# A change to a kernel

A Trainium2 kernel in raw Bass. Each change is traced through the code before it is run; then its result is given, and at the end why.

## The kernel

This version passes the check below. Parts that the changes do not touch are left out, as marked.

~~~python
from contextlib import ExitStack
import concourse.bass as bass
from concourse import mybir
F32 = mybir.dt.float32
F32R = mybir.dt.float32r
BF16 = mybir.dt.bfloat16
F16 = mybir.dt.float16
I32 = mybir.dt.int32
U32 = mybir.dt.uint32
ALU = mybir.AluOpType
ACT = mybir.ActivationFunctionType
AX = mybir.AxisListType
P = 128
PI = 3.1415925
class Step:
    def __init__(self, i, off, unroll):
        self.i, self.off, self.unroll = i, off, unroll
    def __add__(self, k):
        return Step(self.i, self.off + k, self.unroll)
    @property
    def n(self):
        return self.off if isinstance(self.i, int) else self.i * self.unroll + self.off
    def slot(self, ring):
        return self.off % ring
    def turn(self, ring):
        here = self.off // ring
        return here if isinstance(self.i, int) else self.i * (self.unroll // ring) + here
# ... lines 28 to 30 left out
class Links:
    def __init__(self, eng, sem, before):
        self.eng, self.sem, self.before, self.n = eng, sem, before, 0
# ... lines 34 to 39 left out
    def chain(self, instruction):
        self.after(self(instruction))
def audio_tower(nc, x, W, b, g1, b1, g2, b2, W_in, W_out, A_theta, B_real, B_imag, C_real, C_imag,
                norm_w, w_cls, route_bias, w_gate_up, w_down, out):
    BATCH, TIME, FEAT = x.shape
    DIN, D = W.shape
    TIN = DIN // FEAT
    NPATCH = TIME // TIN
    T = BATCH * NPATCH
    R = P
    TILES = -(-T // R)
    RLAST = T - (TILES - 1) * R
    KX = DIN // P
    KD = D // P
    NS = W_in.shape[0]
    KS = NS // P
    DS = A_theta.shape[2]
    NE2 = w_cls.shape[0]
    E = w_gate_up.shape[0]
    I = w_down.shape[1]
# ... lines 60 to 65 left out
    EG = P // HI
    GROUPS = E // EG
    SCALE = 1.5
    ROW = D + E
    RING = 8
    WRING = 4
    x_rows = x[:, 0:NPATCH * TIN, :].rearrange("b (n t) f -> b n (t f)", t=TIN)
# ... lines 73 to 77 left out
    with ctx:
        def sb(name, shape, dt=F32):
            return ctx.enter_context(nc.sbuf_tensor(name, shape, dt))
        def sem(name):
            return ctx.enter_context(nc.semaphore(name))
        bank = [ctx.enter_context(nc.psum_tensor(f"bank{i}", [P, 512], F32)) for i in range(8)]
        p_xT = [bank[0], bank[1]]
        p_tok, p_xnT, p_attn, p_xfT, p_logits, p_table = bank[2:8]
        p_pos = p_logits[:, NE2:NE2 + E]
        p_woT = [p_logits, p_table]
        p_m = [p_attn, p_xfT]
        p_gu, p_xeT, p_y, p_actT = [bank[0], bank[1]], [bank[2], bank[3]], [bank[4], bank[6]], [bank[5], bank[7]]
        ident = sb("ident", [P, P])
        before = sb("before", [P, P], BF16)
# ... lines 92 to 100 left out
        w_hi, w_lo = sb("w_hi", [P, KX, D], F32R), sb("w_lo", [P, KX, D], F32R)
        g1_col, b1_col = sb("g1_col", [P, KX]), sb("b1_col", [P, KX])
        g2_all, b2_all, nw_all = sb("g2_all", [P, D]), sb("b2_all", [P, D]), sb("nw_all", [P, D])
        b_rows, state_rows = sb("b_rows", [P, D], F32R), sb("state_rows", [P, D], F32R)
        halves = sb("halves", [P, P], F32R)
        rb_all = sb("rb_all", [P, NE2])
        w_clsT = sb("w_clsT", [P, KD, NE2])
        m_hi, m_lo = sb("m_hi", [P, KD, D], F32R), sb("m_lo", [P, KD, D], F32R)
        turns = sb("turns", [P, KS, DS], I32)
        gain = sb("gain", [P, KS])
        rest = sb("rest", [P, KS])
        minus_half = sb("minus_half", [P, 1])
        ring = sb("ring", [P, WRING, (KD + KI) * D])
        wgu = [ring[:, r, 0:KD * D].rearrange("p (k n) -> p k n", k=KD) for r in range(WRING)]
        wdn = [ring[:, r, KD * D:(KD + KI) * D].rearrange("p (k n) -> p k n", k=KI) for r in range(WRING)]
        flat = ring[:, :, :].rearrange("p r n -> p (r n)")
# ... lines 117 to 123 stand in the diff
        ones_f = small[:, 4 * D:4 * D + P]
        theta, s_br, s_bi, s_cr, s_ci, s_t1, s_t2, s_cos, s_sin = (
            small[:, 4 * D + P + n * KS * DS:4 * D + P + (n + 1) * KS * DS].rearrange("p (k s) -> p k s", k=KS) for n in range(9))
        xt = [sb(f"xt{u}", [P, DIN]) for u in range(2)]
        x1 = [sb(f"x1_{u}", [P, DIN]) for u in range(2)]
        xT = [sb(f"xT{u}", [P, KX, R], F32R) for u in range(2)]
# ... lines 130 to 139 left out
        hx = [sb(f"hx{u}", [P, D]) for u in range(2)]
        xnT = [sb(f"xnT{u}", [P, KD, R], F32R) for u in range(2)]
        attn_sq, attn_n = sb("attn_sq", [P, D]), sb("attn_n", [P, D])
        mean_sq = sb("mean_sq", [P, 1])
        h2 = [sb(f"h2_{u}", [P, D]) for u in range(2)]
# ... lines 145 to 150 stand in the diff
        mask = [sb(f"mask{u}", [P, NE2], BF16) for u in range(2)]
        mask_sum = [sb(f"mask_sum{u}", [P, E], BF16) for u in range(2)]
        wsel = sb("wsel", [P, NE2])
# ... lines 154 to 175 left out
        def pieces(tile, k, n, at=0):
# ... lines 177 to 179 left out
        xeT_lo = [pieces(xT_lo[:, :, :], KD, P, u * KD * P) for u in range(2)]
        actT = [pieces(xnT[u][:, :, :], KI, P) for u in range(2)]
        actT_lo = [pieces(xnT_lo[:, :, :], KI, P, u * KI * P) for u in range(2)]
        wgu_hi, wgu_lo = ([pieces(w[:, :, :], KD, D), m[:, :, :]] for w, m in ((w_hi, m_hi), (w_lo, m_lo)))
        wdn_hi, wdn_lo = ([pieces(w[:, :, :], KI, D, (KD + u * KI) * D) for u in range(2)] for w in (w_hi, w_lo))
# ... lines 185 to 191 stand in the diff
        state_loaded, w_in_loaded, w_out_loaded = sem("state_loaded"), sem("w_in_loaded"), sem("w_out_loaded")
        w_cls_loaded = sem("w_cls_loaded")
        h2_stored = [sem(f"h2_stored{u}") for u in range(2)]
# ... lines 195 to 198 left out
        made, consts_made, zeros_made = sem("made"), sem("consts_made"), sem("zeros_made")
        setup_links, angles_ready, sincos_ready = sem("setup_links"), sem("angles_ready"), sem("sincos_ready")
        w_in_scaled, rest_ready, part_links = sem("w_in_scaled"), sem("rest_ready"), sem("part_links")
        w_clsT_done, w_clsT_copied = sem("w_clsT_done"), sem("w_clsT_copied")
        w_outT_done, w_outT_copied = sem("w_outT_done"), sem("w_outT_copied")
        m_done, m_hi_ready, m_lo_ready, state_done, state_ready = sem("m_done"), sem("m_hi_ready"), sem("m_lo_ready"), sem("state_done"), sem("state_ready")
        stats_x_links, x_normed, x_transposed, xT_copied = sem("stats_x_links"), sem("x_normed"), sem("x_transposed"), sem("xT_copied")
        xT_lo_ready, xnT_lo_ready = sem("xT_lo_ready"), sem("xnT_lo_ready")
        tok_done, tok_read, ln_h_links, h_ready, xn_ready = sem("tok_done"), sem("tok_read"), sem("ln_h_links"), sem("h_ready"), sem("xn_ready")
# ... lines 208 to 236 left out
        def tile_steps(eng, body, between=None, lag=LAG):
# ... lines 238 to 262 left out
        def over_steps(eng, body, count, extra=1, finish=None):
            with eng.Fori(0, E // RING) as i:
                with eng.If(i * RING < count + extra):
                    for r in range(RING):
# ... lines 267 to 269 left out
                        stand(eng)
            if finish:
                with eng.If(count > E - 1):
                    finish(Step(0, 2 * E - 1, RING))
        def over_count(eng):
# ... lines 275 to 294 stand in the diff
                last = isinstance(t.i, int) and t.off == TILES - 1
                rows = RLAST if last else R
                sp.wait_ge(ready, t.n + 1)
                sp.dma_start(dram[bass.ds(t.n * R, rows), :], sbuf[t.slot(2)][0:rows, :])\
                    .then_inc(stored[t.slot(2)], 16)
            def load_expert(b, e):
                wait(sp, wgu_lo_ready, (b.n - WRING + 1) * 2)
                wait(sp, wdn_lo_ready, b.n - WRING + 1)
                r = b.slot(WRING)
                sp.dma_start(wgu[r], w_gate_up[bass.ds(e, 1)].rearrange("o (k p) n -> p (o k) n", p=P))\
# ... lines 305 to 323 stand in the diff
            def step(s):
                if s.off >= 2:
                    load_x(s)
                store(h2, acc_d, s + -5, h2_ready, h2_stored)
                if has(s + -6):
# ... lines 329 to 335 stand in the diff
                    load_expert(Step(0, s.off - 4, RING), s.off - 4)
            for s in range(TILES + LAG_IO):
                step(Step(0, s, 2))
            sp.wait_ge(tbl_ready, 1)
            sp.dma_start(tbl_d.rearrange("(g p l) -> p g l", g=GROUPS, l=LO), tbl_part[:, :, :]).then_inc(tbl_stored, 16)
            sp.wait_ge(tbl_stored, 16)
            sp.dma_start(tbl_rows, tbl_d.rearrange("(r s) -> r s", s=P)).then_inc(tbl_loaded, 16)
# ... lines 343 to 348 left out
            sp.wait_ge(list_ready, 1)
            over_steps(sp, lambda b_, j: load_expert(b_, over_expert(sp, j)), over_count(sp), 0)
            sp.wait_ge(all_added, 1)
            sp.dma_start(out_d, acc_d[0:T, :]).then_inc(out_stored, 16)
            sp.wait_ge(out_stored, 16)
        @block.gpsimd
        def _(pool):
# ... lines 356 to 366 left out
            pool.iota(iota_lo[:, :, :, :], pattern=[[0, GROUPS], [1, LO], [0, EG]], base=0, channel_multiplier=0, **fits).then_inc(made, 1)
            pool.iota(iota_hi1[:, :, :, :], pattern=[[0, GROUPS], [0, EG], [1, HI]], base=1, channel_multiplier=0, **fits).then_inc(made, 1)
# ... lines 369 to 374 left out
            pool.memset(ones_f, 1.0).then_inc(made, 1)
            pool.wait_ge(made, 15)
            pool.memset(small[NE2:P, 3 * D:4 * D], 0.0).then_inc(made, 1)
            pool.wait_ge(made, 16)
            pool.iota(over_list[:, 0:1], pattern=[[0, 1]], base=E - 1, channel_multiplier=0)
            pool.memset(zero_row, 0.0).then_inc(zeros_made, 1)
            pool.sem_inc(consts_made, 1)
            def move_numbers(t):
# ... lines 383 to 386 left out
                pool.tensor_scalar(token_id[:, :], token_id[:, :], float(R), None, ALU.add).then_inc(numbers_moved, 1)
            def rstd(t, sem_, ready, variance, eps, with_eps, rs, done, mean=None, minus_mean=None, used=None, one_more=None):
# ... lines 389 to 391 left out
                pool.wait_ge(ready, t.n + 1)
# ... lines 393 to 399 left out
                else:
                    links.chain(power)
                    stand(pool)
                    if one_more is not None:
                        links(pool.tensor_scalar(one_more[0:R, :], rs[0:R, :], 1.0, None, ALU.add))
                    pool.tensor_scalar(minus_mean[0:R, :], mean[0:R, :], rs[0:R, :], -1.0, ALU.mult, ALU.mult).then_inc(done, 1)
# ... lines 406 to 421 stand in the diff
            def gather(b_, rows_of):
                r = b_.slot(RING)
                wait(pool, y_ready, b_.n - RING + 1)
# ... lines 425 to 427 left out
            def add_rows(b_, rows_of, n):
# ... lines 429 to 431 left out
                pool.indirect_dma_start(acc_d, bass.IndirectOffsetOnAxis(ap=rows_of[0:n, :], axis=0),
                                        y[b_.slot(YRING)][0:n, :], None, bounds_check=T + P - 1, oob_is_err=True,
                                        compute_op=ALU.add).then_inc(scattered, 16)
# ... lines 435 to 445 left out
            for u in range(2):
                pool.wait_ge(xf_stored[u], 16 * ((TILES - u + 1) // 2))
                pool.wait_ge(h2_stored[u], 16 * ((TILES - u + 1) // 2))
# ... lines 449 to 452 left out
            count = over_count(pool)
# ... lines 454 to 485 left out
        def _(act_e):
            def copy_xT(t):
                if not has(t):
                    return
                u = t.slot(2)
                act_e.wait_ge(x_transposed, t.n + 1)
                wait(act_e, tok_done, t.n - 1)
                half = KX // 2
                for k in range(2):
                    act_e.copy(xT[u][:, k * half:(k + 1) * half, :],
                               p_xT[k][:, 0:half * R].rearrange("p (k r) -> p k r", r=R)).then_inc(xT_copied, 1)
# ... lines 497 to 514 left out
            def normalise(t, used, ready, out_, in_, rs, nm, done, stored=None):
                if not has(t):
                    return
                act_e.wait_ge(ready, t.n + 1)
                wait(act_e, used, t.n - 1)
                if stored:
                    wait(act_e, stored[t.slot(2)], t.turn(2) * 16)
                act_e.activation(out_, in_, ACT.Identity, bias=nm[0:R, :], scale=rs[0:R, :]).then_inc(done, 1)
            def norm_x(t):
                u = t.slot(2)
                normalise(t, x_transposed, rs_x_ready, x1[u][0:R, :], xt[u][0:R, :], rs_x, nm_x, x_normed)
            def norm_h(t):
# ... lines 527 to 537 left out
            def number_tokens(t):
                if not has(t):
                    return
                u = t.slot(2)
                act_e.wait_ge(hot_ready, t.n + 1)
                wait(act_e, numbers_moved, t.n)
# ... lines 544 to 564 stand in the diff
                act_e.activation(s_sin, s_t2, ACT.Sin).then_inc(sincos_ready, 1)
# ... lines 566 to 586 stand in the diff
                act_e.wait_ge(wgu_loaded[w], b_.turn(WRING) * 16 + 16)
                wait(act_e, gu_done, b_.n - 1)
                for k in range(2):
                    act_e.copy(wgu_hi[u][:, k * half:(k + 1) * half, :], wgu[w][:, k * half:(k + 1) * half, :]).then_inc(wgu_hi_ready, 1)
            def split_down(b_):
                u, w = b_.slot(2), b_.slot(WRING)
                act_e.wait_ge(wdn_loaded[w], b_.turn(WRING) * 16 + 16)
                wait(act_e, down_done, b_.n - 1)
                act_e.copy(wdn_hi[u], wdn[w]).then_inc(wdn_hi_ready, 1)
            def copy_xeT(b_):
# ... lines 597 to 599 left out
                act_e.copy(xeT[u], p_xeT[u][:, :].rearrange("p (k s) -> p k s", k=KD)).then_inc(xeT_copied, 1)
# ... lines 601 to 610 left out
            def weigh(b_, e):
# ... lines 612 to 614 left out
                act_e.activation(y[b_.slot(YRING)], p_y[u][:, :], ACT.Copy, scale=xe[b_.slot(RING)][:, bass.ds(e + D, 1)]).then_inc(y_ready, 1)
            act_e.wait_ge(tok_done, TILES)
            act_e.wait_ge(attn_done, TILES)
# ... lines 618 to 621 left out
            count = over_count(act_e)
# ... lines 623 to 649 left out
        def _(dve):
            def stats_x(t):
                if not has(t):
                    return
# ... lines 654 to 660 stand in the diff
                if not has(t):
                    return
                dve.wait_ge(stats_x_links, t.n * 2 + 2)
                wait(dve, rs_x_ready, t.n)
                stand(dve)
                dve.bn_aggr(mv_x[0:R, :], st_x[0:R, :, :].rearrange("p a b -> p (a b)")).then_inc(var_x_ready, 1)
            def low_x(t, k):
                if not has(t):
                    return
                dve.wait_ge(xT_copied, t.n * 2 + k + 1)
                wait(dve, tok_done, t.n)
                half = KX // 2
                dve.tensor_tensor(xT_lo[:, k * half:(k + 1) * half, :], p_xT[k][:, 0:half * R].rearrange("p (k r) -> p k r", r=R),
                                  xT[t.slot(2)][:, k * half:(k + 1) * half, :], ALU.subtract).then_inc(xT_lo_ready, 1)
            def low_xn(t):
# ... lines 676 to 679 left out
                dve.tensor_tensor(xnT_lo[:, :, :], p_xnT[:, 0:KD * R].rearrange("p (k r) -> p k r", r=R),
                                  xnT[t.slot(2)][:, :, :], ALU.subtract).then_inc(xnT_lo_ready, 1)
            class NormH:
                def __init__(self, t):
                    self.t, self.u, self.links = t, t.slot(2), Links(dve, ln_h_links, t.n * 2)
                def stats(self):
                    dve.wait_ge(tok_done, self.t.n + 1)
                    self.links(dve.bn_stats(st_t[0:R, :], p_tok[0:R, :]))
                def aggregate(self):
                    self.links.after(1)
                    stand(dve)
                    dve.bn_aggr(mv_t[0:R, :], st_t[0:R, :]).then_inc(var_t_ready, 1)
                def centre(self):
                    dve.wait_ge(var_t_ready, self.t.n + 1)
                    dve.scalar_tensor_tensor(hc[0:R, :], p_tok[0:R, :], mv_t[0:R, 0:1], g2_all[0:R, :], ALU.subtract, ALU.mult).then_inc(tok_read, 1)
                def scale(self):
                    dve.wait_ge(rs_t_ready, self.t.n + 1)
                    dve.wait_ge(tok_read, self.t.n + 1)
                    wait(dve, hx_ready, self.t.n - 1)
                    dve.scalar_tensor_tensor(h[self.u][0:R, :], hc[0:R, :], rs_t[0:R, :], b2_all[0:R, :], ALU.mult, ALU.add).then_inc(h_ready, 1)
                def stats_of_h(self):
                    dve.wait_ge(h_ready, self.t.n + 1)
                    wait(dve, var_h_ready, self.t.n)
                    self.links(dve.bn_stats(st_h[0:R, :], h[self.u][0:R, :]))
                def aggregate_h(self):
                    self.links.after(2)
                    wait(dve, rs_h_ready, self.t.n)
                    stand(dve)
                    dve.bn_aggr(mv_h[0:R, :], st_h[0:R, :]).then_inc(var_h_ready, 1)
            class NormO:
                def __init__(self, t):
                    self.t, self.u, self.links = t, t.slot(2), Links(dve, ln_o_links, t.n)
                def scale(self):
                    dve.wait_ge(rs_a_ready, self.t.n + 1)
                    wait(dve, h2_ready, self.t.n)
                    dve.scalar_tensor_tensor(attn_n[0:R, :], p_attn[0:R, :], rs_a[0:R, :], nw_all[0:R, :], ALU.mult, ALU.mult).then_inc(attn_read, 1)
                def add(self):
# ... lines 717 to 721 left out
                def stats(self):
                    dve.wait_ge(h2_ready, self.t.n + 1)
                    wait(dve, var_o_ready, self.t.n)
                    self.links(dve.bn_stats(st_o[0:R, :], h2[self.u][0:R, :]))
                def aggregate(self):
                    self.links.after(1)
                    wait(dve, rs_o_ready, self.t.n)
                    stand(dve)
                    dve.bn_aggr(mv_o[0:R, :], st_o[0:R, :]).then_inc(var_o_ready, 1)
            class Route:
# ... lines 732 to 778 left out
                def write(self):
                    self.links.after(11)
                    wait(dve, xf_stored[self.u], self.t.turn(2) * 16)
                    dve.tensor_scalar(xf[self.u][0:R, D:ROW], wsel[0:R, 0:E], wfac[0:R, :], SCALE, ALU.mult, ALU.mult).then_inc(wts_ready, 1)
            class Slots:
# ... lines 784 to 800 left out
                def hot_low(self):
                    self.links.after(4)
                    wait(dve, table_done, self.t.n - 1)
                    wait(dve, id_ready, self.t.n - 1)
                    self.hot(hot_lo, iota_lo, lo, 2, [R, GROUPS, LO, EG])
# ... lines 806 to 820 stand in the diff
                    route.invert()
                    route.bias()
                if norm_o:
                    norm_o.add()
                if route:
                    route.best()
                if route:
                    route.strike()
# ... lines 829 to 836 stand in the diff
                    route.invert_total()
                if norm_o:
                    norm_o.stats()
                if norm_h:
                    norm_h.aggregate()
# ... lines 842 to 861 left out
                if norm_h:
                    norm_h.stats_of_h()
                if route:
                    slots.hot_low()
                if norm_h:
# ... lines 867 to 917 stand in the diff
                links.chain(dve.scalar_tensor_tensor(s_t1, s_cos, 0.0, s_t1, ALU.mult, ALU.add))
                links.chain(dve.tensor_tensor(s_t2, s_t2, s_cr, ALU.mult))
# ... lines 920 to 940 stand in the diff
            links.chain(dve.tensor_scalar(many[:, :], p_tok[0:1, 0:E], float(FEW), None, ALU.is_gt))
            links.chain(dve.tensor_scalar(over[:, :], p_tok[0:1, 0:E], float(P), None, ALU.is_gt))
            links.chain(dve.tensor_tensor_scan(over_sum[:, :], ones_e[:, :], over[:, :], 0.0, ALU.mult, ALU.add))
            links.chain(dve.tensor_tensor(over_rank[:, :], over_sum[:, :], over[:, :], ALU.mult))
            links.chain(dve.tensor_copy(over_list[:, E + RING + 1:E + RING + 2], over_sum[:, E - 1:E]))
            dve.wait_ge(table_done, TILES)
            links.chain(dve.tensor_tensor(tmp_tbl.rearrange("p (a e) -> p a e", e=EG), p_table[:, :].rearrange("p (a e) -> p a e", e=EG),
                                    same_expert[:, :].unsqueeze(1).to_broadcast([P, GROUPS * LO, EG]), ALU.mult))
            dve.tensor_reduce(tbl_part[:, :, :], tmp_tbl.rearrange("p (g l e) -> p g l e", g=GROUPS, e=EG),
                              AX.X, ALU.add).then_inc(tbl_ready, 1)
# ... lines 951 to 959 left out
            dve.scalar_tensor_tensor(slot_row[:, :], p_logits[:, 0:E * HALVES], -1.0, unused, ALU.add, ALU.add).then_inc(slots_ready, 1)
            dve.sem_inc(list_ready, 1)
            def gate_times_up(b_):
# ... lines 963 to 965 left out
                dve.tensor_tensor(act[u], silu[u], p_gu[u][:, I:2 * I], ALU.mult).then_inc(act_ready, 1)
            def low_gate_up(b_, k):
                u, w, half = b_.slot(2), b_.slot(WRING), slice(k * KD // 2, (k + 1) * KD // 2)
                dve.wait_ge(wgu_hi_ready, b_.n * 2 + k + 1)
                dve.tensor_tensor(wgu_lo[u][:, half, :], wgu[w][:, half, :], wgu_hi[u][:, half, :], ALU.subtract).then_inc(wgu_lo_ready, 1)
            def low_down(b_):
                u, w = b_.slot(2), b_.slot(WRING)
                dve.wait_ge(wdn_hi_ready, b_.n + 1)
                dve.tensor_tensor(wdn_lo[u], wdn[w], wdn_hi[u], ALU.subtract).then_inc(wdn_lo_ready, 1)
# ... lines 975 to 982 left out
            first = Step(0, 0, RING)
# ... lines 984 to 986 left out
            count = over_count(dve)
# ... lines 988 to 1009 left out
        def _(pe):
            def transpose_x(t):
# ... lines 1012 to 1017 left out
                for k in range(KX):
                    last = pe.transpose(p_xT[k // half][:, (k % half) * R:(k % half + 1) * R],
                                        x1[t.slot(2)][0:R, k:DIN:KX], ident[0:R, 0:R])
                last.then_inc(x_transposed, 1)
            def transpose_d(t, ready, source, psum, copied, done):
                if not has(t):
                    return
                pe.wait_ge(ready, t.n + 1)
                for each in copied:
                    wait(pe, each, t.n)
                for k in range(KD):
                    last = pe.transpose(psum[:, k * R:(k + 1) * R], source[t.slot(2)][0:R, k * P:(k + 1) * P], ident[0:R, 0:R])
                last.then_inc(done, 1)
            def embed(t, first, last_):
# ... lines 1032 to 1034 left out
                for n in range(first, last_):
# ... lines 1036 to 1039 left out
                    if start_up and part < 2:
                        pe.wait_ge((w_hi_ready, w_lo_ready)[part], k + 1)
# ... lines 1042 to 1045 left out
            def add_bias(t):
                if not has(t):
                    return
                pe.matmul(p_tok[:, :], halves[:, :], b_rows[:, :], start=False, stop=True).then_inc(tok_done, 1)
            def mix(t):
                if not has(t):
                    return
                u = t.slot(2)
                pe.wait_ge(xnT_copied, t.n + 1)
                wait(pe, attn_read, t.n)
                if isinstance(t.i, int) and t.off == 0:
                    pe.wait_ge(m_lo_ready, KD)
                pe.matmul(p_attn[:, :], halves[:, :], state_rows[:, :], start=True, stop=False)
                for part in range(3):
                    if part == 2:
                        pe.wait_ge(xnT_lo_ready, t.n + 1)
                    for k in range(KD):
                        last = pe.matmul(p_attn[:, :], (xnT_lo if part == 2 else xnT[u])[:, k, :], (m_lo if part == 1 else m_hi)[:, k, :],
                                         start=False, stop=(part == 2 and k == KD - 1))
                last.then_inc(attn_done, 1)
            def logits(t):
# ... lines 1067 to 1070 left out
                for k in range(KD):
                    last = pe.matmul(p_logits[0:R, 0:NE2], xfT[t.slot(2)][:, k, :], w_clsT[:, k, :], start=(k == 0), stop=(k == KD - 1))
                last.then_inc(logits_done, 1)
            def positions(t):
                if not has(t):
                    return
                first = isinstance(t.i, int) and t.off == 0
                pe.wait_ge(mask_ready, t.n + 1)
                last = pe.matmul(p_pos[0:R, :], before[0:R, 0:R], mask[t.slot(2)][0:R, 0:E], start=True, stop=first)
                if not first:
                    last = pe.matmul(p_pos[0:R, :], ones[0:R, 0:R], mask_sum[1 - t.slot(2)][0:R, :], start=False, stop=True)
                last.then_inc(pos_done, 1)
            def table(t):
# ... lines 1084 to 1086 left out
                rows, u = RLAST if final else R, t.slot(2)
                pe.wait_ge(id_ready, t.n + 1)
                for g in range(GROUPS):
                    last = pe.matmul(p_table[:, g * P:(g + 1) * P], hot_hi[u][0:rows, g, :, :].rearrange("p l e -> p (l e)"),
                                     id_lo[u][0:rows, g, :, :].rearrange("p l e -> p (l e)"),
                                     start=False, stop=final, skip_group_check=True)
                last.then_inc(table_done, 1)
            def step(s):
                embed(s, 0, KX)
                if has(s + -4):
                    pe.wait_ge(pos_read, (s + -4).n + 1)
                logits(s + -3)
# ... lines 1099 to 1104 stand in the diff
                table(s + -4)
                mix(s + -1)
                transpose_d(s + -2, xf_ready, xf, p_xfT, (xfT_copied,), xf_transposed)
            def set_up():
                pe.wait_ge(w_cls_loaded, 16)
                for k in range(KD):
                    last = pe.transpose(p_logits[:, k * NE2:(k + 1) * NE2], w_cls_sb[:, k * P:(k + 1) * P], ident[0:NE2, 0:NE2])
                last.then_inc(w_clsT_done, 1)
                pe.wait_ge(w_out_loaded, 16)
                for k in range(KS):
                    if k == 0:
                        pe.wait_ge(w_clsT_copied, 1)
                    if k >= 2:
                        pe.wait_ge(w_outT_copied, k - 1)
# ... lines 1119 to 1144 stand in the diff
            last_u = (TILES - 1) % 2
            pe.matmul(p_tok[0:32, 0:E], ones[0:R, 0:32], mask_sum[1 - last_u][0:R, :], start=True, stop=False)
            pe.matmul(p_tok[0:32, 0:E], ones[0:RLAST, 0:32], mask[last_u][0:RLAST, 0:E], start=False, stop=True).then_inc(count_done, 1)
            pe.wait_ge(tbl_loaded, 16)
            pe.transpose(p_logits[:, 0:E * HALVES], tbl_rows, ident[0:E * HALVES, 0:E * HALVES]).then_inc(tbl_transposed, 1)
            def transpose_xe(b_):
                u, r = b_.slot(2), b_.slot(RING)
                pe.wait_ge(gathered[r], b_.turn(RING) * 16 + 16)
                wait(pe, xeT_lo_ready, b_.n - 1)
                for k in range(KD):
                    last = pe.transpose(p_xeT[u][:, k * P:(k + 1) * P], xe[r][:, k * P:(k + 1) * P], ident[:, :])
                last.then_inc(xe_transposed, 1)
            def gate_up(b_):
# ... lines 1158 to 1160 left out
                for part in range(3):
                    if part == 1:
                        pe.wait_ge(xeT_lo_ready, b_.n + 1)
                    for k in range(KD):
                        if part == 0 and k % (KD // 2) == 0:
                            pe.wait_ge(wgu_hi_ready, b_.n * 2 + k // (KD // 2) + 1)
                        if part == 2 and k == 0:
                            pe.wait_ge(wgu_lo_ready, b_.n * 2 + 2)
                        last = pe.matmul(p_gu[u][:, :], (xeT_lo if part == 1 else xeT)[u][:, k, :], (wgu_lo if part == 2 else wgu_hi)[u][:, k, :],
                                         start=(part == 0 and k == 0), stop=(part == 2 and k == KD - 1))
                last.then_inc(gu_done, 1)
            def transpose_act(b_):
# ... lines 1173 to 1175 left out
                for k in range(KI):
                    last = pe.transpose(p_actT[u][:, k * P:(k + 1) * P], act[u][:, k * P:(k + 1) * P], ident[:, :])
                last.then_inc(act_transposed, 1)
            def down(b_):
# ... lines 1180 to 1183 left out
                for part in range(3):
# ... lines 1185 to 1188 left out
                    for k in range(KI):
                        last = pe.matmul(p_y[u][:, :], (actT_lo if part == 1 else actT)[u][:, k, :], (wdn_lo if part == 2 else wdn_hi)[u][:, k, :],
# ... lines 1191 to 1194 left out
            count = over_count(pe)
# ... lines 1196 to 1233 left out
~~~

## The check

Each version is built for the chip and then run in the instruction-level simulator with its race detector on. The run must end, and the outputs must be finite and agree with the reference within bounds. A version can fail by a data race, a semaphore race, a deadlock, NaN or inf, wrong values, a read of memory that it has not written, or a refusal by the build. The simulator fills memory that was never written with NaN and refuses most reads of bytes that still belong to an earlier tile.

## Change 1, to the kernel above

~~~diff
--- before.py
+++ after.py
@@ -117,7 +117,6 @@
         w_in_sb = flat[:, 0:KS * D].rearrange("p (k n) -> p k n", k=KS)
         w_out_sb = flat[:, KS * D:2 * KS * D].rearrange("p (m k) -> p m k", m=KD)
         w_outT = flat[:, 2 * KS * D:3 * KS * D].rearrange("p (k n) -> p k n", k=KS)
-        w_raw = flat[:, 2 * KS * D:(2 * KS + KX) * D].rearrange("p (k n) -> p k n", k=KX)
         small = sb("small", [P, 4 * D + P + 9 * KS * DS])
         b1_part, rest_part, b_all = (small[:, n * D:(n + 1) * D] for n in range(3))
         w_cls_sb = small[0:NE2, 3 * D:4 * D]
@@ -145,6 +144,8 @@
         zero_row = h2[1][:, :]
         xf = [sb(f"xf{u}", [P, ROW]) for u in range(2)]
         xfT = [sb(f"xfT{u}", [P, KD, R]) for u in range(2)]
+        w_raw = [hx[0], hx[1], attn_sq, attn_n] + [z[:, :, :].rearrange("p k r -> p (k r)") for z in xfT] + [z[:, 0:D] for z in xf]
+        w_raw = [z[:, :] for z in w_raw]
         exinv, nmax, ex, exsum = sb("exinv", [P, 1]), sb("nmax", [P, 1]), sb("ex", [P, NE2]), sb("exsum", [P, 1])
         ranked, others = sb("ranked", [P, NE2]), sb("others", [P, NE2])
         top8 = sb("top8", [P, 8])
@@ -185,7 +186,9 @@
         YRING = 4
         y = [z[:, 0:D] for z in (xt[0], xt[1], x1[0], x1[1])]
         x_loaded = [sem(f"x_loaded{u}") for u in range(2)]
-        ln1_loaded, w_tok_loaded, rows_loaded = sem("ln1_loaded"), sem("w_tok_loaded"), sem("rows_loaded")
+        g1_loaded, b1_loaded, rows_loaded = sem("g1_loaded"), sem("b1_loaded"), sem("rows_loaded")
+        PAIRS = KX // 2
+        w_tok_loaded = [sem(f"w_tok_loaded{k}") for k in range(PAIRS)]
         w_hi_ready, w_lo_ready = sem("w_hi_ready"), sem("w_lo_ready")
         halves_ready = sem("halves_ready")
         b1_part_ready, b1_done, b_ready = sem("b1_part_ready"), sem("b1_done"), sem("b_ready")
@@ -275,20 +278,29 @@
             return eng.value_load(over_list[0:1, E + RING + 1:E + RING + 2], min_val=0, max_val=E)
         def over_expert(eng, j):
             return eng.value_load(over_list[0:1, bass.ds(j.n + 1, 1)], min_val=0, max_val=E - 1)
+        PIECES = 12
+        def x_pieces(n):
+            first, rows = n * R, (RLAST if n == TILES - 1 else R)
+            cuts = [0] + [r for r in range(1, rows) if (first + r) % NPATCH == 0] + [rows]
+            pieces = []
+            for a, z in zip(cuts, cuts[1:]):
+                pieces += [(a, min(a + 16, z))] + ([(a + 16, z)] if z - a > 16 else [])
+            while len(pieces) < PIECES:
+                k = max(range(len(pieces)), key=lambda i: pieces[i][1] - pieces[i][0])
+                a, z = pieces[k]
+                pieces[k:k + 1] = [(a, (a + z) // 2), ((a + z) // 2, z)]
+            return pieces
+        def load_pieces(eng, t, first, last):
+            for a, z in x_pieces(t.n)[first:last]:
+                batch, patch = divmod(t.n * R + a, NPATCH)
+                eng.dma_start(xt[t.slot(2)][a:z, :], x_rows[batch:batch + 1, patch:patch + z - a, :]).then_inc(x_loaded[t.slot(2)], 16)
         @block.sync
         def _(sp):
             def load_x(t):
                 if not has(t):
                     return
                 wait(sp, x_normed, t.n - 1)
-                first, rows = t.n * R, (RLAST if t.n == TILES - 1 else R)
-                cuts = [n for n in range(1, rows) if (first + n) % NPATCH == 0]
-                cuts = [cuts[0], cuts[-1]]
-                for a, z in zip([0] + cuts, cuts + [rows]):
-                    batch, patch = divmod(first + a, NPATCH)
-                    batches = max(1, (z - a) // NPATCH)
-                    sp.dma_start(xt[t.slot(2)][a:z, :],
-                                 x_rows[batch:batch + batches, patch:patch + (z - a) // batches, :]).then_inc(x_loaded[t.slot(2)], 16)
+                load_pieces(sp, t, 0, PIECES)
             def store(sbuf, dram, t, ready, stored):
                 if not has(t):
                     return
@@ -305,19 +317,15 @@
                     .then_inc(wgu_loaded[r], 16)
                 sp.dma_start(wdn[r], w_down[bass.ds(e, 1)].rearrange("o (k p) n -> p (o k) n", p=P))\
                     .then_inc(wdn_loaded[r], 16)
-            load_x(Step(0, 0, 2))
-            for column, vector in ((g1_col, g1), (b1_col, b1)):
-                sp.dma_start(column[:, :], vector.rearrange("(p k) -> p k", k=KX)).then_inc(ln1_loaded, 16)
+            load_pieces(sp, Step(0, 0, 2), 0, PIECES // 2)
+            sp.dma_start(g1_col[:, :], g1.rearrange("(p k) -> p k", k=KX)).then_inc(g1_loaded, 16)
             load_x(Step(0, 1, 2))
-            sp.dma_start(w_raw, W.rearrange("(p k) n -> p k n", k=KX)).then_inc(w_tok_loaded, 16)
             for tile, source in ((theta, A_theta), (s_br, B_real), (s_bi, B_imag), (s_cr, C_real), (s_ci, C_imag)):
                 sp.dma_start(tile, source.rearrange("c d s -> (c d) s").rearrange("(p k) s -> p k s", k=KS))\
                     .then_inc(state_loaded, 16)
+            sp.dma_start(b1_col[:, :], b1.rearrange("(p k) -> p k", k=KX)).then_inc(b1_loaded, 16)
             sp.dma_start(w_cls_sb, w_cls).then_inc(w_cls_loaded, 16)
-            sp.dma_start(w_out_sb, W_out.rearrange("(m p) k -> p m k", p=P)).then_inc(w_out_loaded, 16)
-            sp.dma_start(b_all[:, :], b.partition_broadcast(P)).then_inc(rows_loaded, 16)
-            sp.dma_start(w_in_sb, W_in.rearrange("(p k) n -> p k n", k=KS)).then_inc(w_in_loaded, 16)
-            for row, vector in ((g2_all, g2), (b2_all, b2), (nw_all, norm_w), (rb_all, route_bias)):
+            for row, vector in ((b_all, b), (g2_all, g2), (b2_all, b2), (nw_all, norm_w), (rb_all, route_bias)):
                 sp.dma_start(row[:, :], vector.partition_broadcast(P)).then_inc(rows_loaded, 16)
             sp.wait_ge(zeros_made, 1)
             sp.dma_start(acc_d[T:T + P, :], zero_row).then_inc(spare_stored, 16)
@@ -329,7 +337,6 @@
                     sp.wait_ge(xf_ready, (s + -6).n + 1)
                 store(xf, xf_d, s + -6, wts_ready, xf_stored)
                 if s.off == 4:
-                    sp.wait_ge(b1_done, 1)
                     sp.wait_ge(m_done, KD)
                     sp.wait_ge(state_done, 1)
                 if 0 <= s.off - 4 < WRING:
@@ -406,16 +413,12 @@
             def rstd_x(t):
                 rstd(t, x_links, var_x_ready, mv_x[:, 1:2], 1e-6, ve_x, rs_x, rs_x_ready, mv_x[:, 0:1], nm_x, x_normed)
             def step(s):
-                first = isinstance(s.i, int) and s.off == 0
                 rstd(s + -2, a_links, sq_done, mean_sq, 1.1920928955078125e-07, ve_a, rs_a, rs_a_ready)
-                if not first:
-                    rstd_x(s + 2)
+                rstd_x(s + 2)
                 move_numbers(s + -4)
                 rstd(s, t_links, var_t_ready, mv_t[:, 1:2], 1e-6, ve_t, rs_t, rs_t_ready)
                 rstd(s + -2, o_links, var_o_ready, mv_o[:, 1:2], 1e-5, ve_o, rs_o, rs_o_ready, mv_o[:, 0:1], nm_o, xf_ready)
                 rstd(s, h_links, var_h_ready, mv_h[:, 1:2], 1e-5, ve_h, rs_h, rs_h_ready, mv_h[:, 0:1], nm_h, hx_ready, rs1_h)
-                if first:
-                    rstd_x(s + 2)
             rstd_x(Step(0, 0, 2))
             rstd_x(Step(0, 1, 2))
             tile_steps(pool, step)
@@ -544,21 +547,20 @@
                 wait(act_e, table_done, t.n - 1)
                 act_e.activation(id_lo[u][0:R, :, :, :], hot_lo[u][0:R, :, :, :], ACT.Copy, scale=token_id[0:R, :]).then_inc(id_ready, 1)
             def step(s):
-                first = isinstance(s.i, int) and s.off == 0
+                if isinstance(s.i, int) and s.off == 0:
+                    copy_xT(s + 1)
+                    set_up()
+                    return
                 square(s + -2)
                 number_tokens(s + -4)
                 exp(s + -3)
                 norm_h(s + -1)
-                if not first:
-                    norm_x(s + 2)
+                norm_x(s + 2)
                 copy_T(s + -1, xn_transposed, p_xnT, xnT, attn_done, xnT_copied)
                 copy_xT(s + 1)
                 add_hx(s + -1)
                 norm_o(s + -2)
                 copy_T(s + -2, xf_transposed, p_xfT, xfT, logits_done, xfT_copied)
-                if first:
-                    set_up()
-                    norm_x(s + 2)
             def angles():
                 act_e.wait_ge(angles_ready, 1)
                 act_e.activation(s_cos, s_t1, ACT.Sin)
@@ -566,21 +568,33 @@
             def set_up():
                 act_e.wait_ge(w_clsT_done, 1)
                 act_e.copy(w_clsT[:, :, :], p_logits[:, 0:KD * NE2].rearrange("p (k n) -> p k n", k=KD)).then_inc(w_clsT_copied, 1)
-                act_e.wait_ge(b1_part_ready, 1)
                 for k in range(KS):
                     act_e.wait_ge(w_outT_done, k + 1)
                     act_e.copy(w_outT[:, k, :], p_woT[k % 2][:, :]).then_inc(w_outT_copied, 1)
                 angles()
+                act_e.wait_ge(b1_part_ready, 1)
+                norm_x(Step(0, 2, 2))
                 for m in range(KD):
                     act_e.wait_ge(m_done, m + 1)
                     act_e.copy(m_hi[:, m, :], p_m[m % 2][:, :]).then_inc(m_hi_ready, 1)
+            def raise_w(k):
+                act_e.wait_ge(w_tok_loaded[k // 2], 32)
+                act_e.activation(w_hi[:, k, :], w_raw[k], ACT.Copy, scale=g1_col[:, k:k + 1]).then_inc(w_hi_ready, 1)
+            load_pieces(act_e, Step(0, 0, 2), PIECES // 2, PIECES)
+            for k in range(KX):
+                act_e.dma_start(w_raw[k], W.rearrange("(p k) n -> p k n", k=KX)[:, k, :]).then_inc(w_tok_loaded[k // 2], 16)
+            act_e.dma_start(w_out_sb, W_out.rearrange("(m p) k -> p m k", p=P)).then_inc(w_out_loaded, 16)
+            act_e.dma_start(w_in_sb, W_in.rearrange("(p k) n -> p k n", k=KS)).then_inc(w_in_loaded, 16)
+            act_e.wait_ge(g1_loaded, 16)
+            raise_w(0)
+            raise_w(1)
             norm_x(Step(0, 0, 2))
+            for k in range(2, KX // 2 + 1):
+                raise_w(k)
+            copy_xT(Step(0, 0, 2))
+            for k in range(KX // 2 + 1, KX):
+                raise_w(k)
             norm_x(Step(0, 1, 2))
-            copy_xT(Step(0, 0, 2))
-            act_e.wait_ge(ln1_loaded, 32)
-            act_e.wait_ge(w_tok_loaded, 16)
-            for k in range(KX):
-                act_e.activation(w_hi[:, k, :], w_raw[:, k, :], ACT.Copy, scale=g1_col[:, k:k + 1]).then_inc(w_hi_ready, 1)
             tile_steps(act_e, step)
             def split_gate_up(b_):
                 u, w, half = b_.slot(2), b_.slot(WRING), KD // 2
@@ -654,7 +668,7 @@
                 u = t.slot(2)
                 links = Links(dve, stats_x_links, t.n * 2)
                 wait(dve, var_x_ready, t.n)
-                dve.wait_ge(x_loaded[u], (t.turn(2) + 1) * 16 * 3)
+                dve.wait_ge(x_loaded[u], (t.turn(2) + 1) * 16 * PIECES)
                 links(dve.bn_stats(st_x[0:R, 0, :], xt[u][0:R, 0:DIN // 2]))
                 links(dve.bn_stats(st_x[0:R, 1, :], xt[u][0:R, DIN // 2:DIN]))
             def aggr_x(t):
@@ -806,15 +820,15 @@
                 def hot_high(self):
                     self.hot(hot_hi, iota_hi1, hi1, 3, [R, GROUPS, EG, HI]).then_inc(hot_ready, 1)
             def step(s):
-                first = isinstance(s.i, int) and s.off == 0
+                if isinstance(s.i, int) and s.off == 0:
+                    first_step(s)
+                    return
                 norm_h, norm_o = has(s) and NormH(s), has(s + -2) and NormO(s + -2)
                 route, slots = has(s + -3) and Route(s + -3), has(s + -3) and Slots(s + -3)
-                if not first:
-                    stats_x(s + 2)
+                stats_x(s + 2)
                 if route:
                     route.maximum()
-                if not first:
-                    aggr_x(s + 2)
+                aggr_x(s + 2)
                 if norm_o:
                     norm_o.scale()
                 if route:
@@ -829,8 +843,6 @@
                     route.choose()
                     route.weights()
                     route.total()
-                if first:
-                    set_up()
                 if norm_h:
                     norm_h.stats()
                 if route:
@@ -867,51 +879,49 @@
                     norm_h.aggregate_h()
                 if route:
                     slots.hot_high()
-                if first:
-                    set_up_end()
-                    stats_x(s + 2)
-                    aggr_x(s + 2)
-            def weighted_sum(out_, blocks, column, count, ready, before_it):
+            def weighted_sum(out_, blocks, column, ready, before_it):
                 links = Links(dve, part_links, before_it)
-                links.chain(dve.tensor_scalar(out_, blocks[:, 0, :], column[:, 0:1], None, ALU.mult))
-                for k in range(1, count):
-                    last = dve.scalar_tensor_tensor(out_, blocks[:, k, :], column[:, k:k + 1], out_, ALU.mult, ALU.add)
-                    if k < count - 1:
+                links.chain(dve.tensor_scalar(out_, blocks[0], column[:, 0:1], None, ALU.mult))
+                for k in range(1, len(blocks)):
+                    last = dve.scalar_tensor_tensor(out_, blocks[k], column[:, k:k + 1], out_, ALU.mult, ALU.add)
+                    if k < len(blocks) - 1:
                         links.chain(last)
                 last.then_inc(ready, 1)
-            def set_up_end():
-                for m in range(KD):
-                    dve.wait_ge(m_hi_ready, m + 1)
-                    dve.tensor_tensor(m_lo[:, m, :], p_m[m % 2][:, :], m_hi[:, m, :], ALU.subtract).then_inc(m_lo_ready, 1)
-                    if m == 1:
-                        dve.wait_ge(state_done, 1)
-                        dve.tensor_copy(state_rows[:, :], p_xnT[:, :]).then_inc(state_ready, 1)
-                        dve.wait_ge(state_ready, 1)
-                        dve.tensor_tensor(state_rows[P // 2:P, :], p_xnT[P // 2:P, :], state_rows[P // 2:P, :], ALU.subtract).then_inc(state_ready, 1)
-            def set_up():
+            def lower_w(k):
+                dve.wait_ge(w_hi_ready, k + 1)
+                dve.scalar_tensor_tensor(w_lo[:, k, :], w_raw[k], g1_col[:, k:k + 1], w_hi[:, k, :], ALU.mult, ALU.subtract).then_inc(w_lo_ready, 1)
+            def lower_m(m):
+                dve.wait_ge(m_hi_ready, m + 1)
+                dve.tensor_tensor(m_lo[:, m, :], p_m[m % 2][:, :], m_hi[:, m, :], ALU.subtract).then_inc(m_lo_ready, 1)
+            def first_step(s):
                 links = Links(dve, setup_links, 0)
-                dve.wait_ge(state_loaded, 16 * 5)
                 dve.wait_ge(consts_made, 1)
                 links.chain(dve.tensor_scalar(same_i[:, :], same_i[:, :], HI.bit_length() - 1, None, ALU.arith_shift_right))
                 links.chain(dve.tensor_scalar(same_expert[:, :], same_i[:, :], 0.0, None, ALU.is_equal))
+                dve.tensor_scalar(halves[:, :], ones_f, 2.0 / P, None, ALU.mult).then_inc(halves_ready, 1)
+                dve.wait_ge(state_loaded, 16 * 5)
                 links.chain(dve.tensor_tensor(s_br, s_br, s_cr, ALU.mult))
                 links.chain(dve.tensor_tensor(s_bi, s_bi, s_ci, ALU.mult))
                 links.chain(dve.tensor_tensor(s_br, s_br, s_bi, ALU.subtract))
                 links.chain(dve.tensor_reduce(gain[:, :], s_br, AX.X, ALU.add))
+                dve.wait_ge(b1_loaded, 16)
+                weighted_sum(b1_part, w_raw, b1_col, b1_part_ready, 0)
                 dve.wait_ge(w_in_loaded, 16)
                 for k in range(KS):
-                    last = dve.tensor_scalar(w_in_sb[:, k, :], w_in_sb[:, k, :], gain[:, k:k + 1], None, ALU.mult)
-                last.then_inc(w_in_scaled, 1)
+                    dve.tensor_scalar(w_in_sb[:, k, :], w_in_sb[:, k, :], gain[:, k:k + 1], None, ALU.mult).then_inc(w_in_scaled, 1)
+                links.chain(dve.tensor_scalar(turns[:, :, :], theta, 0.5 / PI, None, ALU.mult))
+                links.chain(dve.scalar_tensor_tensor(s_t2, turns[:, :, :], -2 * PI, theta, ALU.mult, ALU.add))
+                links.chain(dve.tensor_scalar(s_t2, s_t2, -PI, PI, ALU.max, ALU.min))
+                links.chain(dve.scalar_tensor_tensor(s_t1, s_t2, -1.0, s_t2, ALU.mult, ALU.max))
+                dve.tensor_scalar(s_t1, s_t1, -1.0, PI / 2, ALU.mult, ALU.add).then_inc(angles_ready, 1)
+                stats_x(s + 2)
+                aggr_x(s + 2)
                 dve.wait_ge(rows_loaded, 16 * 5)
                 dve.wait_ge(b1_done, 1)
                 links.chain(dve.tensor_tensor(b_all, p_xnT[:, :], b_all, ALU.add))
                 links.chain(dve.tensor_copy(b_rows[:, :], b_all))
                 dve.tensor_tensor(b_rows[P // 2:P, :], b_all[P // 2:P, :], b_rows[P // 2:P, :], ALU.subtract).then_inc(b_ready, 1)
-                links.chain(dve.tensor_scalar(turns[:, :, :], theta, 0.5 / PI, None, ALU.mult))
-                links.chain(dve.scalar_tensor_tensor(s_t2, turns[:, :, :], -2 * PI, theta, ALU.mult, ALU.add))
-                links.chain(dve.tensor_scalar(s_t2, s_t2, -PI, PI, ALU.max, ALU.min))
-                links.chain(dve.scalar_tensor_tensor(s_t1, s_t2, -1.0, s_t2, ALU.mult, ALU.max))
-                dve.tensor_scalar(s_t1, s_t1, -1.0, PI / 2, ALU.mult, ALU.add).then_inc(angles_ready, 1)
+                lower_m(0)
                 dve.wait_ge(sincos_ready, 1)
                 links.chain(dve.tensor_scalar(s_t1, s_sin, 0.0, None, ALU.mult))
                 links.chain(dve.scalar_tensor_tensor(s_t2, s_cos, 0.0, s_t1, ALU.mult, ALU.subtract))
@@ -920,21 +930,37 @@
                 links.chain(dve.tensor_tensor(s_t1, s_t1, s_ci, ALU.mult))
                 links.chain(dve.tensor_tensor(s_t2, s_t2, s_t1, ALU.subtract))
                 links.chain(dve.tensor_reduce(rest[:, :], s_t2, AX.X, ALU.add))
+                lower_m(1)
+                norm_h = NormH(s)
+                norm_h.stats()
+                norm_h.aggregate()
+                norm_h.centre()
+                norm_h.scale()
+                norm_h.stats_of_h()
+                norm_h.aggregate_h()
+                low_x(s + 1, 0)
+                low_x(s + 1, 1)
                 dve.wait_ge(w_outT_copied, KS)
-                weighted_sum(rest_part, w_outT, rest, KS, rest_ready, 0 + KX - 1)
+                weighted_sum(rest_part, [w_outT[:, k, :] for k in range(KS)], rest, rest_ready, 0 + KX - 1)
+                lower_m(2)
+                lower_m(3)
+                dve.wait_ge(state_done, 1)
+                dve.tensor_copy(state_rows[:, :], p_xnT[:, :]).then_inc(state_ready, 1)
+                dve.wait_ge(state_ready, 1)
+                dve.tensor_tensor(state_rows[P // 2:P, :], p_xnT[P // 2:P, :], state_rows[P // 2:P, :], ALU.subtract).then_inc(state_ready, 1)
             stats_x(Step(0, 0, 2))
             aggr_x(Step(0, 0, 2))
+            dve.wait_ge(g1_loaded, 16)
+            lower_w(0)
+            lower_w(1)
             stats_x(Step(0, 1, 2))
             aggr_x(Step(0, 1, 2))
+            for k in range(2, KX // 2 + 1):
+                lower_w(k)
             low_x(Step(0, 0, 2), 0)
             low_x(Step(0, 0, 2), 1)
-            dve.wait_ge(ln1_loaded, 32)
-            for k in range(KX):
-                dve.wait_ge(w_hi_ready, k + 1)
-                dve.scalar_tensor_tensor(w_lo[:, k, :], w_raw[:, k, :], g1_col[:, k:k + 1], w_hi[:, k, :], ALU.mult, ALU.subtract).then_inc(w_lo_ready, 1)
-            dve.wait_ge(consts_made, 1)
-            dve.tensor_scalar(halves[:, :], ones_f, 2.0 / P, None, ALU.mult).then_inc(halves_ready, 1)
-            weighted_sum(b1_part, w_raw, b1_col, KX, b1_part_ready, 0)
+            for k in range(KX // 2 + 1, KX):
+                lower_w(k)
             tile_steps(dve, step)
             links = Links(dve, tail_links, 0)
             dve.wait_ge(count_done, 1)
@@ -1099,6 +1125,8 @@
                 embed(s, KX, 3 * KX)
                 if not (isinstance(s.i, int) and s.off == 0):
                     add_bias(s)
+                if isinstance(s.i, int) and s.off == 1:
+                    pe.wait_ge(state_ready, 2)
                 transpose_d(s + -1, xn_ready, xn, p_xnT, (xnT_copied, xnT_lo_ready), xn_transposed)
                 transpose_x(s + 1)
                 positions(s + -3)
@@ -1119,26 +1147,27 @@
                     for m in range(KD):
                         last = pe.transpose(p_woT[k % 2][:, m * P:(m + 1) * P], w_out_sb[:, m, k:NS:KS], ident[:, :])
                     last.then_inc(w_outT_done, 1)
-                pe.wait_ge(b1_part_ready, 1)
-                pe.matmul(p_xnT[:, :], ones_f, b1_part, start=True, stop=True).then_inc(b1_done, 1)
-                pe.wait_ge(b_ready, 1)
-                pe.wait_ge(halves_ready, 1)
-                add_bias(Step(0, 0, 2))
                 pe.wait_ge(w_outT_copied, KS)
-                pe.wait_ge(w_in_scaled, 1)
+                pe.wait_ge(zeros_made, 1)
+                pe.matmul(p_table[:, :], zero_row[:, 0:P], zero_row[:, 0:GROUPS * P], start=True, stop=False, skip_group_check=True)
                 for m in range(KD):
                     if m >= 2:
                         pe.wait_ge(m_lo_ready, m - 1)
-                    if m == 2:
-                        pe.wait_ge(rest_ready, 1)
-                        pe.matmul(p_xnT[:, :], ones_f, rest_part, start=True, stop=True).then_inc(state_done, 1)
-                        pe.wait_ge(zeros_made, 1)
-                        pe.matmul(p_table[:, :], zero_row[:, 0:P], zero_row[:, 0:GROUPS * P], start=True, stop=False, skip_group_check=True)
                     for k in range(KS):
+                        if m == 0:
+                            pe.wait_ge(w_in_scaled, k + 1)
                         last = pe.matmul(p_m[m % 2][:, :], w_in_sb[:, k, m * P:(m + 1) * P], w_outT[:, k, :],
                                          start=(k == 0), stop=(k == KS - 1))
                     last.then_inc(m_done, 1)
-                pe.wait_ge(state_ready, 2)
+                    if m == 0:
+                        pe.wait_ge(b1_part_ready, 1)
+                        pe.matmul(p_xnT[:, :], ones_f, b1_part, start=True, stop=True).then_inc(b1_done, 1)
+                    if m == 1:
+                        pe.wait_ge(b_ready, 1)
+                        pe.wait_ge(halves_ready, 1)
+                        add_bias(Step(0, 0, 2))
+                pe.wait_ge(rest_ready, 1)
+                pe.matmul(p_xnT[:, :], ones_f, rest_part, start=True, stop=True).then_inc(state_done, 1)
             pe.wait_ge(consts_made, 1)
             transpose_x(Step(0, 0, 2))
             tile_steps(pe, step, set_up)
~~~

### Trace

1. Hunks in diff order.
 - `w_raw` leaves `flat` and becomes eight slices: `hx[0]`, `hx[1]`, `attn_sq`, `attn_n`, `xfT[0..1]`, `xf[0..1][:, 0:D]`.
 - `ln1_loaded` becomes `g1_loaded` and `b1_loaded`; `w_tok_loaded` becomes a list of `PAIRS`.
 - `x_pieces` and `load_pieces` cut a tile load into 12 DMAs.
 - SP loses the W, W_out and W_in loads, `b` joins the row loop, and its `b1_done` wait goes.
 - Pool always runs `rstd_x(s + 2)` early.
 - ACT gets a short step 0, a new `set_up`, `raise_w` and its own DMAs.
 - `stats_x` waits for `PIECES`.
 - DVE step 0 becomes `first_step`.
 - PE moves its `state_ready` wait to step 1 and reorders `set_up`.

2. Shapes. A bank holds 512 fp32. `p_tok` takes D columns and `b1_part` is D wide, consistent with D=512 and KD=4. The list has eight entries; `half * R` with half = KX//2 = 4 gives 512 columns, so KX=8. `xfT` flattened is 4*128 = 512 columns, equal to D. `weighted_sum` now runs over `len(blocks)` = 8: one chained op plus k=1..6 gives 7 link counts, and the later sum starts at `0 + KX - 1` = 7. These agree. No SBUF is added.

3. Who fills `w_raw`? ACT issues eight DMAs, two per `w_tok_loaded` semaphore. `raise_w(k)` waits for 32, the full total of both. The Trainium skill's DMA page says only the full count means that all data landed, and 32 is that. `lower_w(k)` waits `w_hi_ready` k+1, hence follows the landing. `weighted_sum(b1_part, w_raw, ...)` comes after `lower_w(7)` and after `b1_loaded`.

4. Can the true owners overwrite `w_raw` too soon? `hx`, `attn_sq`, `xfT` and `xf[:, 0:D]` are written by ACT at steps 1 and 2; ACT `set_up` in step 0 has `act_e.wait_ge(b1_part_ready, 1)`. `attn_n` is written by DVE at step 2, behind its own reads, which the chained `part_links` waits of `weighted_sum` cover, and ACT's read of it raised `w_hi_ready`, which DVE waited for. Early scratch uses in the left-out lines cannot be checked. The printed owners are ordered.

5. Removed waits for the old overlap. `w_outT` shared bytes with `w_raw`; it no longer does, so ACT copying `w_outT` before `b1_part_ready` hits no reader. SP's expert loads overwrite `flat`: `m_done` KD covers the PE reads of `w_in_sb` and `w_outT`, and `state_done` follows `rest_ready`, the DVE read of `w_outT`. `b1_part` lies in `small`.

6. Tile loads. Does the slice `[first:last]` drop rows? The old code used `cuts[0]` and `cuts[-1]` with a piece between them, so several cuts per tile existed. With NPATCH near 31 the segments are 31,31,31,31,4: nine pieces, grown to 12 by halving. With 25, 25*5+3 gives eleven. Only about 20 or less would exceed 12, and NPATCH is not printed. No piece crosses a batch, since cuts fall on batch edges. Tile 0: SP issues 0..5 and ACT 6..11, both on `x_loaded[0]`, total 192; tile 2 makes 384. Tile 2's load waits `x_normed` 1, which follows the wait for 192, so no increments mix.

7. Preamble cycle check. ACT: raise 0,1; norm_x(0). DVE: stats 0, lower 0,1, stats 1. Pool `rstd_x(1)` needs `x_normed` 1, which ACT gives. ACT then raises 2..4, runs copy_xT(0) after PE's transpose, raises 5..7, and runs norm_x(1). DVE lowers 2..4, runs low_x(0), lowers 5..7. Each wait has an earlier source.

8. Step 0. PE embeds tile 0, transposes x(1) (`x_normed` 2), and enters `set_up`. ACT copy_xT(1) takes `x_transposed` 2, then copies `w_clsT` and `w_outT`. PE waits all `w_outT_copied` before the zero matmul into `p_table`, which is also `p_woT[1]`: safe. DVE makes `halves`, gain, `b1_part`, scales W_in and raises `angles_ready`. Its stats_x(2) needs SP's load of tile 2, which needs `x_normed` 1 and, ahead of it on SP, `zeros_made`. PE m=0 needs `w_in_scaled` k+1, then `b1_part_ready`, and gives `b1_done`. PE m=1 finishes and then waits `b_ready`.

9. Can DVE and ACT block each other there? DVE raises `b_ready` from `b1_done` and 5*16 rows (b, g2, b2, nw, rb: five). `lower_m(0)` needs `m_hi_ready` 1. ACT reaches it after `angles` (ready), `b1_part_ready` and norm_x(2), which needs `rs_x_ready` 3; Pool gets `var_x_ready` 3 from aggr_x(2), issued before `lower_m(0)`, and needs `x_normed` 2. So m_hi 1 and 2 come. The sincos chain runs, then `lower_m(1)`. `norm_h.stats` needs `tok_done` 1 from `add_bias`, behind `b_ready`: met. `scale` needs `rs_t_ready` 1; Pool does `rstd_x` first and then this one, with var_x already given. low_x(1) needs `xT_copied` 3 and 4 and `tok_done` 1: met.

10. Banks. `p_m[0]` is rewritten at m=2 after `m_lo_ready` 1, which follows ACT's copy and DVE's read; m=3 waits 2. `p_xnT`: b1 matmul, DVE reads, `b_ready`, then the state matmul behind `rest_ready`. DVE reads it under `state_done`. The next writer is transpose_d of tile 0 at PE step 1, behind the added `pe.wait_ge(state_ready, 2)`, the right total of two increments. `mix(0)` waits `m_lo_ready` KD before writing `p_attn`; `p_xfT` is first transposed into after that. The PSUM page of the Trainium skill calls simultaneous access by two engines to a bank and quadrant a collision; ACT and DVE alternate `p_m` banks with waits per m, so none meets.

11. Same-engine hazards on DVE: `gain`, `rest` and the `s_t*` ops are chained, and `weighted_sum` waits on each partial. `s_t1` is rewritten only after `sincos_ready`, raised by ACT's second Sin; the strict FIFO puts the first before it. `state_rows` is read back after `state_ready` 1.

12. Step 1 follows: stats_x(3) needs SP's load at s=3 behind `x_normed` 2, already given. PE embed(1) needs `tok_read` from `centre`, already issued.

13. Forecast. The riskiest access is the W staging in `hx`, `xf`, `xfT` and `attn_*`, closed by ACT's `b1_part_ready` wait. What remains is a left-out scratch use or an NPATCH small enough to overflow 12 pieces. A pass is expected.

Verdict before the run: it passes the check (chance of passing: 80 in 100).

### Result

The version passed the check. It also gave the right result on a Trainium2 chip.

## Why change 1 passed

A near version failed with a data race:

~~~text
PsumBankConflict: PSUM bank conflict (core 0): PE WRITE(bank3) and the earlier DVE READ(bank3) both use PSUM bank 3, partitions 0-31, and nothing orders them: the earlier instruction is DVE instruction #78 and engine PE is only synchronized with DVE instructions through #75.
Prior Instruction I-5021 : DVE TensorCopy wait:S[state_done]>=1 out=[dt.float32r@state_rows_set:[[512, 128], [1, 512]]] in=[dt.float32@bank3_set:[[512, 128], [1, 512]]]  update:S[state_ready]++1
[cut]
~~~

From that version to this one:

~~~diff
--- before.py
+++ after.py
@@ -1082,5 +1082,4 @@
                 if isinstance(t.i, int) and t.off == 0:
                     pe.wait_ge(m_lo_ready, KD)
-                    pe.wait_ge(state_ready, 2)
                 pe.matmul(p_attn[:, :], halves[:, :], state_rows[:, :], start=True, stop=False)
                 for part in range(3):
@@ -1127,4 +1126,6 @@
                 if not (isinstance(s.i, int) and s.off == 0):
                     add_bias(s)
+                if isinstance(s.i, int) and s.off == 1:
+                    pe.wait_ge(state_ready, 2)
                 transpose_d(s + -1, xn_ready, xn, p_xnT, (xnT_copied, xnT_lo_ready), xn_transposed)
                 transpose_x(s + 1)
~~~

The change moves the state matmul to the end of PE `set_up`, into `p_xnT`, which the slice `bank[2:8]` makes bank 3. DVE then reads that bank twice: `dve.tensor_copy(state_rows[:, :], p_xnT[:, :])` and the subtract on `p_xnT[P // 2:P, :]`, each adding one to `state_ready`. PE no longer waits for them inside `set_up`. Its next write to bank 3 is `transpose_d(s + -1, xn_ready, xn, p_xnT, ...)` at step 1 for tile 0. The waits on `xnT_copied` and `xnT_lo_ready` have no earlier tile to wait for there, and `xn_ready` says nothing about the state reads. The line that keeps it right is `pe.wait_ge(state_ready, 2)` under `s.off == 1`, placed before that call. Two is the full total, so both reads are over.

The near version had the same wait inside `mix`, which runs after the `p_xnT` transposes of the step. Its message names PE WRITE(bank3) against the DVE TensorCopy that waits for `state_done`, with PE synchronized only through DVE #75 while the read is #78. The message does not print the PE instruction; it is likely a transpose of tile 0. The rule, that accesses of two engines to one bank and quadrant must be ordered, comes from the message and from the Trainium skill's PSUM page.

The trace in hindsight. Step 10 decided it: it found transpose_d of tile 0 as the next writer of `p_xnT` and closed it with `state_ready` 2, the very pair in the near version's message. Step 13 ranked the W staging as riskier, and step 4 had closed that with `b1_part_ready` for the tiles that ACT writes and with DVE's own waits for `attn_n`.

Step 6 has one false bound: "Only about 20 or less would exceed 12". NPATCH 21 also does: six segments of 21 give 12 pieces and the 2 rows left give a thirteenth. NPATCH is not printed, so step 6 rested on guessed values; the pass settles that for the tested shape. Early scratch uses (step 4) and the waits of `embed` (step 12) rested on left-out lines; the pass shows no fault from either in the run.

To carry over. When set-up work in a PSUM bank is moved later and its wait with it, find the next write to that same bank in the steady loop and check that the wait for all the reads stands before that write, not merely before the use of the copied result.
